# Pacing of the embedding gathers on the GpSimd queue: completion waits replaced by a small memset and a wait after each gather

A Trainium2 kernel in raw Bass, reviewed for correctness before it was run.

## The reference

~~~python
import numpy as np
import jax
import jax.numpy as jnp
def _softmax(x, axis=-1):
    return jax.nn.softmax(x, axis=axis)
def _gelu(x):
    return jax.nn.gelu(x, approximate=True)
def _silu(x):
    return jax.nn.silu(x)
def _sigmoid(x):
    return jax.nn.sigmoid(x)
def _layernorm(x, axis=-1, eps=1e-05):
    m = jnp.mean(x, axis=axis, keepdims=True)
    v = jnp.var(x, axis=axis, keepdims=True)
    return (x - m) / jnp.sqrt(v + eps)
def _scatter_add(tgt, idx, src, axis=0):
    return tgt.at[idx].add(src)
def _segment_sum(src, seg, n):
    return jax.ops.segment_sum(src, seg, n)
kernel_name = 'mk_rec_standalone_d1_rec_r8_9939aa'
def setup_inputs(seed: int=0):
    np.random.seed(seed)
    _w = jnp.asarray
    def _rec_inputs():
        import jax
        import jax.numpy as jnp
        _rk = jax.random.key(seed)
        r_x_dense = -0.00338568 + 1.0005 * jax.random.normal(jax.random.fold_in(_rk, 1), (1024, 13), jnp.float32)
        r_x_sparse = jnp.stack([jax.random.randint(jax.random.fold_in(jax.random.fold_in(_rk, 2), 0), (1024,), 6, 49999, jnp.int32), jax.random.randint(jax.random.fold_in(jax.random.fold_in(_rk, 2), 1), (1024,), 4, 49989, jnp.int32), jax.random.randint(jax.random.fold_in(jax.random.fold_in(_rk, 2), 2), (1024,), 0, 49999, jnp.int32), jax.random.randint(jax.random.fold_in(jax.random.fold_in(_rk, 2), 3), (1024,), 0, 49991, jnp.int32), jax.random.randint(jax.random.fold_in(jax.random.fold_in(_rk, 2), 4), (1024,), 1, 49996, jnp.int32), jax.random.randint(jax.random.fold_in(jax.random.fold_in(_rk, 2), 5), (1024,), 1, 6250, jnp.int32), jax.random.randint(jax.random.fold_in(jax.random.fold_in(_rk, 2), 6), (1024,), 0, 49994, jnp.int32), jax.random.randint(jax.random.fold_in(jax.random.fold_in(_rk, 2), 7), (1024,), 6, 49999, jnp.int32), jax.random.randint(jax.random.fold_in(jax.random.fold_in(_rk, 2), 8), (1024,), 0, 6250, jnp.int32), jax.random.randint(jax.random.fold_in(jax.random.fold_in(_rk, 2), 9), (1024,), 5, 49999, jnp.int32), jax.random.randint(jax.random.fold_in(jax.random.fold_in(_rk, 2), 10), (1024,), 2, 49994, jnp.int32), jax.random.randint(jax.random.fold_in(jax.random.fold_in(_rk, 2), 11), (1024,), 5, 49997, jnp.int32), jax.random.randint(jax.random.fold_in(jax.random.fold_in(_rk, 2), 12), (1024,), 0, 49999, jnp.int32), jax.random.randint(jax.random.fold_in(jax.random.fold_in(_rk, 2), 13), (1024,), 1, 49998, jnp.int32), jax.random.randint(jax.random.fold_in(jax.random.fold_in(_rk, 2), 14), (1024,), 1, 49994, jnp.int32), jax.random.randint(jax.random.fold_in(jax.random.fold_in(_rk, 2), 15), (1024,), 2, 6250, jnp.int32), jax.random.randint(jax.random.fold_in(jax.random.fold_in(_rk, 2), 16), (1024,), 4, 49999, jnp.int32), jax.random.randint(jax.random.fold_in(jax.random.fold_in(_rk, 2), 17), (1024,), 0, 6250, jnp.int32), jax.random.randint(jax.random.fold_in(jax.random.fold_in(_rk, 2), 18), (1024,), 1, 49998, jnp.int32), jax.random.randint(jax.random.fold_in(jax.random.fold_in(_rk, 2), 19), (1024,), 1, 49998, jnp.int32), jax.random.randint(jax.random.fold_in(jax.random.fold_in(_rk, 2), 20), (1024,), 2, 49998, jnp.int32), jax.random.randint(jax.random.fold_in(jax.random.fold_in(_rk, 2), 21), (1024,), 2, 49995, jnp.int32), jax.random.randint(jax.random.fold_in(jax.random.fold_in(_rk, 2), 22), (1024,), 3, 49998, jnp.int32), jax.random.randint(jax.random.fold_in(jax.random.fold_in(_rk, 2), 23), (1024,), 2, 49997, jnp.int32), jax.random.randint(jax.random.fold_in(jax.random.fold_in(_rk, 2), 24), (1024,), 9, 6250, jnp.int32), jax.random.randint(jax.random.fold_in(jax.random.fold_in(_rk, 2), 25), (1024,), 2, 49993, jnp.int32)], axis=1)
        return (r_x_dense, r_x_sparse)
    r_x_dense, r_x_sparse = _rec_inputs()
    def _L0_rec_setup():
        import jax, jax.numpy as jnp
        import numpy as np
        N_DENSE = 13
        N_FIELDS = 26
        VOCAB = 6250
        K = 64
        BATCH = 2048
        HID = N_FIELDS * (N_FIELDS - 1) // 2 + N_FIELDS * K + N_DENSE
        key = jax.random.key(seed)
        ks = jax.random.split(key, 7)
        x_dense = jax.random.normal(ks[0], (BATCH, N_DENSE), dtype=jnp.float32)
        x_sparse = jax.random.randint(ks[1], (BATCH, N_FIELDS), 0, VOCAB)
        lim_e = np.sqrt(6.0 / (VOCAB + K))
        emb_tables = jax.random.uniform(ks[2], (N_FIELDS, VOCAB, K), minval=-lim_e, maxval=lim_e, dtype=jnp.float32)
        lim1 = np.sqrt(1.0 / HID)
        w1 = jax.random.uniform(ks[3], (HID, HID), minval=-lim1, maxval=lim1, dtype=jnp.float32)
        b1 = jax.random.uniform(ks[4], (HID,), minval=-lim1, maxval=lim1, dtype=jnp.float32)
        w2 = jax.random.uniform(ks[5], (HID, 1), minval=-lim1, maxval=lim1, dtype=jnp.float32)
        b2 = jax.random.uniform(ks[6], (1,), minval=-lim1, maxval=lim1, dtype=jnp.float32)
        return {'x_dense': x_dense, 'x_sparse': x_sparse, 'emb_tables': emb_tables, 'w1': w1, 'b1': b1, 'w2': w2, 'b2': b2}
    _L0_rec_all = _L0_rec_setup()
    _L0_rec_in = {k: v for k, v in _L0_rec_all.items() if k in ('emb_tables', 'w1', 'b1', 'w2', 'b2')}
    del _L0_rec_all
    return {'r_x_dense': r_x_dense, 'r_x_sparse': r_x_sparse, 'L0_rec_emb_tables': _L0_rec_in['emb_tables'], 'L0_rec_w1': _L0_rec_in['w1'], 'L0_rec_b1': _L0_rec_in['b1'], 'L0_rec_w2': _L0_rec_in['w2'], 'L0_rec_b2': _L0_rec_in['b2']}
def reference(r_x_dense, r_x_sparse, L0_rec_emb_tables, L0_rec_w1, L0_rec_b1, L0_rec_w2, L0_rec_b2):
    import jax
    import jax.numpy as jnp
    def _L0_rec_ref(x_dense, x_sparse, emb_tables, w1, b1, w2, b2):
        import jax, jax.numpy as jnp
        import numpy as np
        N_DENSE = 13
        N_FIELDS = 26
        VOCAB = 6250
        K = 64
        BATCH = 2048
        HID = N_FIELDS * (N_FIELDS - 1) // 2 + N_FIELDS * K + N_DENSE
        B = x_dense.shape[0]
        field_idx = jnp.arange(N_FIELDS)
        sparse_embed = emb_tables[field_idx[None, :], x_sparse]
        z = sparse_embed.reshape(B, N_FIELDS * K)
        gram = jnp.einsum('bik,bjk->bij', sparse_embed, sparse_embed)
        iu, ju = jnp.triu_indices(N_FIELDS, k=1)
        inner = gram[:, iu, ju]
        dnn_in = jnp.concatenate([x_dense, z, inner], axis=-1)
        h = jax.nn.relu(dnn_in @ w1 + b1)
        out = jax.nn.sigmoid(h @ w2 + b2)
        return out
    y = _L0_rec_ref(r_x_dense, r_x_sparse, L0_rec_emb_tables, L0_rec_w1, L0_rec_b1, L0_rec_w2, L0_rec_b2)
    return y
_drawn_inputs = setup_inputs
def setup_inputs(seed=0):
    import zlib
    import numpy as np
    out = dict(_drawn_inputs(seed))
    spreads = {}
    factors = {'r_x_dense': 5.385,
     'L0_rec_emb_tables': 8.0,
     'L0_rec_w1': 6.286,
     'L0_rec_b1': 8.0,
     'L0_rec_w2': 7.992}
    for name, (base, spread) in spreads.items():
        noise = np.random.default_rng([zlib.crc32(name.encode()), seed]).standard_normal(out[name].shape)
        drawn = base * np.exp(spread * noise) if base else spread * noise
        out[name] = jnp.asarray(drawn.astype(out[name].dtype))
    for name, factor in factors.items():
        out[name] = (out[name] * factor).astype(out[name].dtype)
    return out
~~~

## The kernel before

This version passed the check below.

~~~python
import concourse.bass as bass
from concourse import mybir
from contextlib import ExitStack
def product_interaction_mlp_kernel(nc, x_dense, x_sparse, emb, w1, b1, w2, b2, out):
    fp32 = mybir.dt.float32
    f32r = mybir.dt.float32r
    i32 = mybir.dt.int32
    ALU = mybir.AluOpType
    ACT = mybir.ActivationFunctionType
    AX = mybir.AxisListType
    P = 128
    BATCH, DENSE = x_dense.shape
    FIELDS, VOCAB, K = emb.shape
    HID = w1.shape[0]
    TILES = BATCH // P
    GROUP = 2
    PAIRS = FIELDS * (FIELDS - 1) // 2
    FP = FIELDS // 2
    TAIL = PAIRS + DENSE + 1
    TT = -(-TAIL // P)
    KT = FP + TT
    FIRST_PAIRS = (TT - 1) * P - DENSE - 1
    FULL = (TT - 1) * P
    HEAD = 64
    REST = PAIRS - FIRST_PAIRS - HEAD
    LOW_X = HEAD + REST
    LOW_W = slice(96, 96 + REST)
    SECOND = HEAD + 3 * REST
    PAIR_ROWS = HID - PAIRS
    HALVES = 2
    CW = [502, 500]
    HW = sum(CW)
    HSTEP = HID - HW
    CHUNKS = 4
    COL = [h * HSTEP + o for h in range(HALVES) for o in (0, CW[0])]
    WIDTH = CW * HALVES
    WIDE = 3
    EARLY_PAIRS = 2
    JOINT = [[((0,), 0, 1), ((1,), 0, 1)] + [((0, 1), k, 1) for k in range(1, FP)],
             [((2, 3), k, min(2, FP - k)) for k in range(0, FP, 2)]]
    RUNS = [[(1, [0], [0]), (0, [0], [0]), (1, [0], [1]), (0, [0], [1])]]
    RUNS += [[(1, [k], [0, 1]), (0, [k], [0, 1])] for k in (1, 2, 3)]
    RUNS += [[(0, [k], [0, 1]), (1, [k], [0, 1]), (1, [k + 1], [0, 1]), (0, [k + 1], [0, 1])] for k in (4, 6, 8)]
    RUNS += [[(0, [10], [0, 1]), (1, [10], [0, 1]), (1, [11, 12], [0, 1]), (0, [11, 12], [0, 1])]]
    CLOSE = 2
    BATCHES = [(0, 3), (3, 4), (7, 4), (11, FP - 11)]
    PARTS_OF = [(0, 7), (7, FP - 7)]
    QUAD = 32
    SIDES = 4
    APART = P // SIDES
    GB = 8
    GBANKS = APART // GB
    WARM_UP = 36
    XS = 4
    LEAD = 4
    AHEAD = 2.5
    SPREAD = 0.6
    TAIL_AFTER = {(1, 0, 9): [(0, 1)], (1, 0, 10): [(0, 0)], (2, 0, 4): [(1, 0)]}
    TURN, PIECES_OF, BATCH_OF = [], [], {}
    def add_turn(pair, h, ks, kind, tiles=None, pieces_of=None):
        TURN.append((ks, [3, 2] if h and pair == 0 else [2 * h, 2 * h + 1],
                     [GROUP * pair + b for b in (range(GROUP) if tiles is None else tiles)], kind))
        PIECES_OF.append(len(TURN) - 1 if pieces_of is None else pieces_of)
    for q, turns in enumerate(RUNS):
        for h, ks, tiles in turns:
            BATCH_OF[len(TURN)] = q
            add_turn(0, h, ks, "Z", tiles, len(TURN) - 2 if q == 0 and tiles == [1] else None)
    for pair in range(1, TILES // GROUP):
        for h in range(HALVES):
            split = pair == 1 and h == 0
            last = FP if split else KT
            for ks in [[k] for k in range(last - CLOSE)] + [list(range(last - CLOSE, last))]:
                add_turn(pair, h, ks, "Z" if split else "F")
                for tail_of in TAIL_AFTER.get((pair, h, ks[-1]), []):
                    add_turn(tail_of[0], tail_of[1], list(range(FP, KT)), "E")
    TURNS = len(TURN)
    PIECE = [(u, k) for u in range(TURNS) if PIECES_OF[u] == u for k in TURN[u][0]]
    PIECES = len(PIECE)
    FIRST_PIECE = [PIECE.index((PIECES_OF[u], TURN[u][0][0])) for u in range(TURNS)]
    FREE_AFTER = [max(v for v in range(TURNS) if PIECES_OF[v] == u) + 1 for u, _ in PIECE]
    LOADS = [(m, i) for m in range(PIECES) for i in range(2 if PIECE[m][1] == KT - 1 else 1)]
    FIRST_LOAD = [LOADS.index((m, 0)) for m in range(PIECES)] + [len(LOADS)]
    def sum_in(u, t, c):
        kind = TURN[u][3]
        if kind == "Z" and c == WIDE:
            return ("C", t, BATCH_OF[u])
        return (kind, t, c)
    def sums_of(u):
        _, cs, tiles, kind = TURN[u]
        return [sum_in(u, t, c) for c in cs for t in tiles]
    LAST_OF, FIRST_OF = {}, {}
    for u in range(TURNS):
        for s in sums_of(u):
            LAST_OF[s] = u
            FIRST_OF.setdefault(s, u)
    CLOSED = [s for u in range(TURNS) for s in sums_of(u) if LAST_OF[s] == u]
    SUMS = [s for s in CLOSED if s[0] in "EF"]
    ZSUMS = [s for s in CLOSED if s[0] == "Z" or s[0] == "C" and s[2] == 0]
    ADDED = [s for s in CLOSED if s[0] == "E" or s[0] == "C" and s[2] > 0]
    SIGNALLED = [s for s in CLOSED if s != sums_of(LAST_OF[s])[-1]]
    def kept(t, c):
        return GROUP * c + t % GROUP
    PLAN = {
        ('J', 0): [-0.8, 1.0, 2.1, 5.1, 6.1, 8.9, 10.6, 13.1, 14.6, 17.1, 18.6, 20.1, 20.9, 22.4],
        ('J', 1): [25.3, 25.8, 28.6, 29.9, 33.1, 35.0, 37.4],
        ('O', 0): [15.5, 23.8],
        ('G', 0): [24.7, 24.9, 25.5, 26.2],
        ('R', 0): [28.3],
        ('X', 0): [33.4],
        ('O', 1): [28.1, 29.8],
        ('G', 1): [31.6, 31.7, 31.7, 32.5],
        ('R', 1): [33.4],
        ('X', 1): [35.2],
        ('O', 2): [35.8, 38.3],
        ('G', 2): [40.4, 41.0, 41.2, 42.5],
        ('R', 2): [44.8],
        ('X', 2): [50.7],
        ('O', 3): [44.7, 45.2],
        ('G', 3): [48.2, 48.3, 49.5, 49.6],
        ('R', 3): [50.3],
        ('X', 3): [52.2],
        ('T', 4): [51.2, 51.6, 52.8, 54.2],
        ('O', 4): [53.8, 54.8],
        ('G', 4): [56.1, 56.3, 56.8, 56.9],
        ('R', 4): [58.3],
        ('X', 4): [66.5],
        ('T', 5): [53.5, 54.0, 54.1, 56.0],
        ('O', 5): [60.1, 60.5],
        ('G', 5): [63.9, 64.4, 64.5, 65.5],
        ('R', 5): [65.9],
        ('X', 5): [67.2],
        ('T', 6): [77.4, 77.9, 81.6, 82.0],
        ('O', 6): [86.3, 87.2],
        ('G', 6): [88.7, 88.7, 88.8, 89.1],
        ('R', 6): [90.5],
        ('X', 6): [93.5],
        ('T', 7): [73.6, 73.8, 77.5, 80.1],
        ('O', 7): [91.0, 92.4],
        ('G', 7): [94.7, 95.4, 95.7, 95.7],
        ('R', 7): [96.4],
        ('X', 7): [97.5],
    }
    WARM = []
    KINDS = "JTOGRXW"
    plan = [(int(10 * u + 0.5), KINDS.index(kind), t, q, kind)
            for (kind, t), places in PLAN.items() for q, u in enumerate(places)]
    plan += [(int(10 * u + 0.5), KINDS.index("W"), i, n, "W") for i, (u, n) in enumerate(WARM)]
    EARLY, LATE, WITHIN = {}, {}, {}
    for u, _, t, q, kind in sorted(plan):
        (EARLY if u % 10 < 5 else LATE).setdefault(u // 10, []).append((kind, t, q))
        if u % 10 >= 8:
            WITHIN.setdefault(u // 10 + 1, []).append((kind, t, q))
    FIRST = -1
    ORDER = [e for u in range(FIRST, TURNS) for e in EARLY.get(u, []) + LATE.get(u, [])]
    UNIT = {e: u for u in range(FIRST, TURNS) for e in EARLY.get(u, []) + LATE.get(u, [])}
    def count(kinds, event):
        return sum(e[0] in kinds for e in ORDER[:ORDER.index(event) + 1])
    def between(u):
        return [e for e in EARLY.get(u, []) + LATE.get(u, []) if e not in WITHIN.get(u + 1, [])]
    BANKS = 8
    SEATS = [[] for _ in range(BANKS)]
    SEAT = {}
    def sit(who, b):
        for n in (b, b + 1) if who[0] == "G" else (b,):
            SEATS[n].append(who)
        SEAT[who] = b
    wide_turns = len(BATCH_OF)
    seen = {}
    for u in range(FIRST, TURNS):
        sides = [6, 7] if u < wide_turns else [4, 5, 6, 7]
        here = [s for s in sums_of(u) if FIRST_OF[s] == u] if u >= 0 else []
        for who in here + WITHIN.get(u, []) + between(u):
            kind, t, c = who
            if kind in "OR":
                continue
            if kind == "Z":
                b = GROUP * c + t % GROUP
            elif kind == "F":
                b = GROUP * (c % 2) + t % GROUP
            elif kind == "G":
                b = min(sides[::2], key=lambda n: max(seen.get(n, n - BANKS), seen.get(n + 1, n + 1 - BANKS)))
                seen[b + 1] = len(SEAT) + 1
            else:
                b = min(sides, key=lambda n: seen.get(n, n - BANKS))
            sit(who, b)
            seen[b] = len(SEAT)
    def seated_before(who):
        out = []
        for seats in SEATS:
            n = seats.index(who) if who in seats else 0
            if n and seats[n - 1] not in out:
                out.append(seats[n - 1])
        return out
    def slices_of(event):
        kind, t, q = event
        if kind == "J":
            tiles, first, n = JOINT[t][q]
            return [(b, k) for b in tiles for k in range(first, first + n)]
        first, n = BATCHES[q]
        return [(t, k) for k in range(first, first + n)]
    def slices_event(t, k):
        if t < GROUP * EARLY_PAIRS:
            return next(("J", t // GROUP, q) for q, (tiles, first, n) in enumerate(JOINT[t // GROUP])
                        if t in tiles and first <= k < first + n)
        return next(("T", t, q) for q, (first, n) in enumerate(BATCHES) if first <= k < first + n)
    GATHERS = [(b, f) for pair in range(EARLY_PAIRS) for tiles, first, n in JOINT[pair]
               for k in range(first, first + n) for b in tiles for f in (2 * k, 2 * k + 1)]
    GATHERS += [(t, f) for t in range(GROUP * EARLY_PAIRS, TILES) for f in range(FIELDS)]
    GATE, due = {}, TURNS
    for t, f in reversed(GATHERS):
        due = min(due - SPREAD, UNIT[slices_event(t, f // 2)] - AHEAD)
        GATE[(t, f)] = int(due)
    def placed(q, s):
        quad = (APART * s + GB * q) // QUAD
        m0 = GB * q % QUAD
        return slice(QUAD * quad, QUAD * (quad + 1)), slice(m0, m0 + GB)
    SPL = 6
    RAW = 4
    def turns_before(m):
        return FREE_AFTER[m - SPL] if m >= SPL else 0
    def by_act(t):
        return (0, 1, 2) if t < 4 else (0, 2)
    def act_banks(t, q):
        return sum(len(by_act(b)) for b in range(t)) + sum(g <= q for g in by_act(t))
    def dve_banks(t, q):
        return GBANKS * t + q + 1 - act_banks(t, q)
    ACT_COPIES = (0, 1, 2, 3)
    two = "p a s f b -> p f (a s) b"
    sorted_rows = "p (a s b) -> p s a b"
    emb_rows = emb.rearrange("f v k -> (f v) k")
    def row_of(i):
        return sum(FIELDS - 1 - m for m in range(i))
    with ExitStack() as ctx:
        def sb(name, shape, dt):
            return ctx.enter_context(nc.sbuf_tensor(name, shape, dt))
        def sem(name):
            return ctx.enter_context(nc.semaphore(name))
        idx = sb("idx", [P, TILES, FIELDS], i32)
        ident = sb("ident", [P, P], fp32)
        dense = sb("dense", [P, TILES, DENSE], fp32)
        w2b = sb("w2b", [P, HALVES, HW], fp32)
        b2b = sb("b2b", [TILES, 1], fp32)
        z = sb("z", [P, 2, FIELDS * K], fp32)
        x_hi = sb("x_hi", [P, XS, KT, P], f32r)
        x_lo = sb("x_lo", [P, XS, KT, P], f32r)
        pair_u = sb("pair_u", [P, APART // 2, SIDES, QUAD, 2], f32r)
        pair_v = sb("pair_v", [P, APART // 2, SIDES, QUAD, 2], f32r)
        gram = sb("gram", [P, QUAD, FIELDS], fp32)
        square = sb("square", [P, FIELDS, QUAD], fp32)
        wrap = gram[:].bitcast(i32).rearrange("p (t m) f -> p t (m f)", t=QUAD)[:, 0:TILES, :]
        base = square[:].bitcast(i32).rearrange("p f m -> p (f m)").rearrange("p (t f) -> p t f", f=FIELDS)[:, 0:TILES, :]
        tail = sb("tail", [P, (TT + 1) * P], fp32)
        tail_head = tail[:, FULL:FULL + 3 * HEAD].rearrange("p (c h) -> p c h", c=3)
        tail_rest = tail[:, FULL + 3 * HEAD:FULL + 3 * HEAD + 3 * REST].rearrange("p (c r) -> p c r", c=3)
        w_raw = sb("w_raw", [P, RAW, HW], fp32)
        w_hi = sb("w_hi", [P, SPL, HW], f32r)
        w_lo = sb("w_lo", [P, SPL, HW], f32r)
        zpart = sb("zpart", [P, GROUP * CHUNKS, CW[0]], fp32)
        weighed = sb("weighed", [P, CW[0]], mybir.dt.bfloat16)
        parts = sb("parts", [P, TILES * CHUNKS], fp32)
        logits = sb("logits", [P, TILES], fp32)
        y = sb("y", [TILES, P], fp32)
        early = sb("early", [P, 1], fp32)
        ps = ctx.enter_context(nc.psum_tensor("ps", [P, BANKS, 512], fp32))
        idx_in = sem("idx_in")
        idx_rest = sem("idx_rest")
        dense_in = sem("dense_in")
        w2_in = sem("w2_in")
        b2_in = sem("b2_in")
        w_in = [sem(f"w_in{j}") for j in range(RAW)]
        base_done = sem("base_done")
        ident_zero = sem("ident_zero")
        ident_done = sem("ident_done")
        idx_step = sem("idx_step")
        idx_done = sem("idx_done")
        w2_zero = sem("w2_zero")
        gathered_j = [[sem(f"gathered_j{p}_{q}") for q in range(len(JOINT[p]))] for p in range(EARLY_PAIRS)]
        gathered = [[sem(f"gathered{z}_{q}") for q in range(len(BATCHES))] for z in range(2)]
        transposed = sem("transposed")
        x_hi_done = sem("x_hi_done")
        x_lo_done = sem("x_lo_done")
        pairs_act = sem("pairs_act")
        pairs_dve = sem("pairs_dve")
        gram_made = sem("gram_made")
        gram_act = sem("gram_act")
        gram_dve = sem("gram_dve")
        pad_zero = sem("pad_zero")
        turned = sem("turned")
        tail_done = sem("tail_done")
        w_hi_done = sem("w_hi_done")
        w_lo_done = sem("w_lo_done")
        w_used = sem("w_used")
        sum_made = sem("sum_made")
        zpart_done = sem("zpart_done")
        added = sem("added")
        weighed_done = sem("weighed_done")
        sum_done = sem("sum_done")
        y_made = sem("y_made")
        y_done = sem("y_done")
        out_done = sem("out_done")
        block = ctx.enter_context(nc.Block())
        def ahead(u):
            return [m for m in range(2, PIECES) if max(PIECE[m][0] - LEAD, turns_before(m) - 1, 0) == u]
        def bank(event):
            return ps[:, SEAT[event], :]
        def transfers(n):
            m, i = LOADS[n]
            return {FP: 4, KT - 1: 7 if i else 2}.get(PIECE[m][1], 1)
        def wanted(t, q, s):
            b = SEAT[("G", t, q)]
            of = ps[QUAD * s:QUAD * (s + 1), b:b + 2, :].rearrange("p n (m c) -> p (n m) c", c=P)
            of = of[:, :, QUAD * s:QUAD * (s + 1)].rearrange("p m (r k) -> p m r k", r=2)
            rows, at = placed(q, s)
            return gram[rows, at, :].rearrange("p m (k r) -> p m r k", r=2), of[:, :, :, 0:FP]
        def raw_count(m):
            return 16 * sum(transfers(i) for i in range(m % RAW, m + 1, RAW))
        def raw(n):
            return w_raw[0:SECOND if LOADS[n][1] else P, n % RAW, :]
        def high_of(n):
            m, i = LOADS[n]
            return w_lo[0:SECOND, m % SPL, :] if i else w_hi[:, m % SPL, :]
        def sum_ended(engine, s):
            if s in SIGNALLED:
                engine.wait_ge(sum_made, SIGNALLED.index(s) + 1)
            else:
                engine.wait_ge(w_used, LAST_OF[s] + 1)
        @block.sync
        def _(sp):
            by_tile = x_sparse.rearrange("(t p) f -> p t f", p=P)
            sp.dma_start(idx[:, 0:GROUP, :], by_tile[:, 0:GROUP, :]).then_inc(idx_in, 16)
            def load(n):
                (m, i), slot = LOADS[n], n % RAW
                u, k = PIECE[m]
                lo = min(COL[c] for c in TURN[u][1])
                cols = slice(lo, lo + HW)
                if n >= RAW:
                    sp.wait_ge(w_lo_done, n - RAW + 1)
                def put(at, first, count):
                    sp.dma_start(w_raw[at:at + count, slot, :], w1[first:first + count, cols]).then_inc(w_in[slot], 16)
                if k < FP:
                    put(0, DENSE + P * k, P)
                elif k == FP:
                    put(0, 0, DENSE)
                    sp.dma_start(w_raw[DENSE:DENSE + 1, slot, :], b1[cols].unsqueeze(0)).then_inc(w_in[slot], 16)
                    n = P - DENSE - 1
                    put(DENSE + 1, PAIR_ROWS, n // 16 * 16)
                    put(DENSE + 1 + n // 16 * 16, PAIR_ROWS + n // 16 * 16, n % 16)
                elif k < KT - 1:
                    put(0, PAIR_ROWS + P * (k - FP) - DENSE - 1, P)
                else:
                    put(0, PAIR_ROWS + FIRST_PAIRS, HEAD)
                    if i == 0:
                        put(HEAD, PAIR_ROWS + FIRST_PAIRS, HEAD)
                    else:
                        for c in range(3):
                            at = HEAD + REST * c
                            put(at, HID - REST, 16)
                            put(at + 16, HID - REST + 16, REST - 16)
            load(0)
            sp.dma_start(idx[:, GROUP:TILES, :], by_tile[:, GROUP:TILES, :]).then_inc(idx_rest, 16)
            for n in range(1, 6):
                load(n)
            for n in range(6, len(LOADS)):
                if n == 26:
                    sp.wait_ge(w2_zero, 1)
                    for h in range(HALVES):
                        o = 2 if h else 0
                        sp.dma_start(w2b[:, h, o:HW],
                                     w2[h * HSTEP + o:h * HSTEP + HW, :].rearrange("n o -> o n")
                                     .broadcast_to([P, HW - o])).then_inc(w2_in, 16)
                    sp.dma_start(b2b[:], b2.unsqueeze(0).broadcast_to([TILES, 1])).then_inc(b2_in, 16)
                if n == 14:
                    for b in range(2):
                        for s in range(SIDES):
                            sp.dma_start(dense[APART * s + b:APART * (s + 1):2, :, :],
                                         x_dense.rearrange("(t a s b) d -> s b a t d", a=APART // 2, s=SIDES, b=2)[s, b]
                                         ).then_inc(dense_in, 16)
                load(n)
            sp.wait_ge(y_done, 1)
            sp.dma_start(out.rearrange("(t p) o -> t (p o)", p=P), y[:]).then_inc(out_done, 16)
            sp.wait_ge(out_done, 16)
        @block.gpsimd
        def _(pool):
            nc.gpsimd.iota(base[:], pattern=[[0, TILES], [VOCAB, FIELDS]], base=0,
                           channel_multiplier=0).then_inc(base_done, 1)
            nc.gpsimd.memset(ident[:], 0.0).then_inc(ident_zero, 1)
            pool.wait_ge(ident_zero, 1)
            nc.gpsimd.affine_select(out=ident[:], in_=ident[:], compare_op=ALU.not_equal, fill=1.0, base=0,
                                    pattern=[[-1, P]], channel_multiplier=1).then_inc(ident_done, 1)
            def landed(n):
                t, f = GATHERS[n]
                event = slices_event(t, f // 2)
                if t < GROUP * EARLY_PAIRS:
                    done, earlier = gathered_j[event[1]][event[2]], 0
                else:
                    done, earlier = gathered[t % 2][event[2]], 2 * BATCHES[event[2]][1] * (t // GROUP - EARLY_PAIRS)
                mine = sum(1 for b, g in GATHERS[:n + 1] if slices_event(b, g // 2) == event)
                pool.wait_ge(done, 16 * (earlier + mine))
            def gather(t, k, done):
                for f in (2 * k, 2 * k + 1):
                    n = GATHERS.index((t, f))
                    if GATE[(t, f)] > 0:
                        pool.wait_ge(w_used, GATE[(t, f)])
                    if n and n % 4 == 0:
                        landed(n - 1)
                    pool.indirect_dma_start(
                        out=z[:, t % 2, K * f:K * (f + 1)], out_offset=None, in_=emb_rows,
                        in_offset=bass.IndirectOffsetOnAxis(ap=idx[:, t, f:f + 1], axis=0),
                    ).then_inc(done, 16)
            pool.wait_ge(idx_done, 1)
            for pair in range(EARLY_PAIRS):
                if pair == 1:
                    pool.wait_ge(idx_done, 2)
                for q, (tiles, first, n) in enumerate(JOINT[pair]):
                    if pair:
                        pool.wait_ge(transposed, count("JTX", slices_event(tiles[-1] - GROUP, first + n - 1)))
                    for k in range(first, first + n):
                        for t in tiles:
                            gather(t, k, gathered_j[pair][q])
            for t in range(GROUP * EARLY_PAIRS, TILES):
                for q, (first, n) in enumerate(BATCHES):
                    pool.wait_ge(transposed, count("JTX", slices_event(t - GROUP, first + n - 1)))
                    for k in range(first, first + n):
                        gather(t, k, gathered[t % 2][q])
        @block.tensor
        def _(pe):
            def bank_free(who):
                for before in seated_before(who):
                    kind, t, q = before
                    if kind == "G" and q in by_act(t):
                        pe.wait_ge(gram_act, act_banks(t, q))
                    elif kind == "G":
                        pe.wait_ge(gram_dve, dve_banks(t, q))
                    elif kind in "JTX":
                        pe.wait_ge(x_lo_done, count("JTX", before))
                    elif kind == "Z" or kind == "C" and q == 0:
                        pe.wait_ge(zpart_done, ZSUMS.index(before) + 1)
                    elif kind in "CE":
                        pe.wait_ge(added, ADDED.index(before) + 1)
                    elif kind == "F":
                        pe.wait_ge(weighed_done, SUMS.index(before) + 1)
            def keep_warm(t, n):
                bank_free(("W", t, n))
                for _ in range(n):
                    nc.tensor.matmul(bank(("W", t, n))[:, 0:P], ident[:], ident[:], start=True, stop=True)
            def transpose_z(event):
                kind, t, q = event
                slices = slices_of(event)
                if kind == "J":
                    pe.wait_ge(gathered_j[t][q], 16 * 2 * len(slices))
                else:
                    pe.wait_ge(gathered[t % 2][q], 16 * 2 * len(slices) * (t // GROUP - EARLY_PAIRS + 1))
                bank_free(event)
                for j, (b, k) in enumerate(slices):
                    last = nc.tensor.transpose(bank(event)[:, P * j:P * (j + 1)],
                                               z[:, b % 2, P * k:P * (k + 1)], ident[:])
                last.then_inc(transposed, 1)
            def pair_products(t, q):
                if q == 0:
                    if t == 0:
                        pe.wait_ge(pad_zero, 1)
                    pe.wait_ge(pairs_act, len(PARTS_OF) * (t + 1))
                    pe.wait_ge(pairs_dve, len(PARTS_OF) * (t + 1))
                bank_free(("G", t, q))
                for g in range(GB):
                    row, b = GB * q + g, SEAT[("G", t, q)] + g // 4
                    last = nc.tensor.matmul(
                        ps[:, b, P * (g % 4):P * (g % 4 + 1)],
                        pair_u[:, row // 2, :, :, row % 2].rearrange("p s f -> p (s f)"),
                        pair_v[:, row // 2, :, :, row % 2].rearrange("p s f -> p (s f)"), start=True, stop=True)
                last.then_inc(gram_made, 1)
            def transpose_tail(t):
                pe.wait_ge(tail_done, t + 1)
                bank_free(("X", t, 0))
                for j in range(TT + 1):
                    last = nc.tensor.transpose(bank(("X", t, 0))[:, P * j:P * (j + 1)].rearrange(sorted_rows, s=SIDES, b=2),
                                               tail[:, P * j:P * (j + 1)], ident[:])
                last.then_inc(transposed, 1)
            def multiply(m):
                ks, cs, tiles, kind = TURN[m]
                lo = min(COL[c] for c in cs)
                def wait_x(done, t, k):
                    if k < FP and k == slices_of(slices_event(t, k))[0][1]:
                        pe.wait_ge(done, count("JTX", slices_event(t, k)))
                    if k == FP:
                        pe.wait_ge(done, count("JTX", ("X", t, 0)))
                def into(c, t):
                    return ps[:, SEAT[sum_in(m, t, c)], 0:WIDTH[c]]
                def of_w(w, c, k):
                    slot, at = (FIRST_PIECE[m] + ks.index(k)) % SPL, COL[c] - lo
                    return w[0:SECOND if k == KT - 1 and w is w_lo else P, slot, at:at + WIDTH[c]]
                def high_parts(c, t, k):
                    s = sum_in(m, t, c)
                    first = FIRST_OF[s] == m and k == ks[0]
                    if first:
                        bank_free(s)
                    wait_x(x_hi_done, t, k)
                    hi = x_hi[:, t % XS, k, :]
                    nc.tensor.matmul(into(c, t), hi, of_w(w_hi, c, k), start=first, stop=False)
                    if k < KT - 1:
                        nc.tensor.matmul(into(c, t), hi, of_w(w_lo, c, k), start=False, stop=False)
                def low_part(c, t, k):
                    s = sum_in(m, t, c)
                    end = LAST_OF[s] == m and k == ks[-1]
                    wait_x(x_lo_done, t, k)
                    if k < KT - 1:
                        low, by = x_lo[:, t % XS, k, :], of_w(w_hi, c, k)
                    else:
                        low, by = x_lo[0:SECOND, t % XS, k, :], of_w(w_lo, c, k)
                    last = nc.tensor.matmul(into(c, t), low, by, start=False, stop=end)
                    if end and s in SIGNALLED:
                        last.then_inc(sum_made, 1)
                    return last
                pe.wait_ge(w_hi_done, FIRST_LOAD[FIRST_PIECE[m] + len(ks)])
                pe.wait_ge(w_lo_done, FIRST_LOAD[FIRST_PIECE[m] + len(ks)])
                if LAST_OF[sums_of(m)[0]] == m or LAST_OF[sums_of(m)[-1]] == m:
                    for c in cs:
                        for t in tiles:
                            for k in ks:
                                high_parts(c, t, k)
                                last = low_part(c, t, k)
                        if c == cs[0]:
                            work_within(m)
                else:
                    for c in cs:
                        for t in tiles:
                            high_parts(c, t, ks[0])
                    work_within(m)
                    for c in cs:
                        for t in tiles:
                            last = low_part(c, t, ks[0])
                last.then_inc(w_used, 1)
            PARTS = {"J": lambda t, q: transpose_z(("J", t, q)), "T": lambda t, q: transpose_z(("T", t, q)),
                     "G": pair_products, "R": lambda t, q: None,
                     "X": lambda t, _: transpose_tail(t), "O": lambda t, q: None, "W": keep_warm}
            def work_within(u):
                for kind, t, q in WITHIN.get(u, []):
                    PARTS[kind](t, q)
            pe.wait_ge(ident_done, 1)
            for _ in range(WARM_UP):
                nc.tensor.matmul(ps[:, BANKS - 1, 0:P], ident[:], ident[:], start=True, stop=True)
            for u in range(FIRST, TURNS):
                if u >= 0:
                    multiply(u)
                for kind, t, q in between(u):
                    PARTS[kind](t, q)
            pe.wait_ge(sum_done, 1)
            nc.tensor.transpose(ps[0:TILES, BANKS - 1, 0:P], logits[:], ident[:]).then_inc(y_made, 1)
        @block.scalar
        def _(act):
            def split_piece(m):
                if turns_before(m):
                    act.wait_ge(w_used, turns_before(m))
                for n in range(FIRST_LOAD[m], FIRST_LOAD[m + 1]):
                    act.wait_ge(w_in[n % RAW], raw_count(n))
                    nc.scalar.copy(high_of(n), raw(n)).then_inc(w_hi_done, 1)
            def high_z(event):
                kind, t, _ = event
                slices = slices_of(event)
                act.wait_ge(transposed, count("JTX", event))
                (t, k), n = slices[0], slices[-1][1] - slices[0][1] + 1
                b = len(slices) // n
                nc.scalar.copy(x_hi[:, t % XS:t % XS + b, k:k + n, :],
                               bank(event)[:, 0:b * n * P].rearrange("p (t k b) -> p t k b", t=b, b=P)
                               ).then_inc(x_hi_done, 1)
            def pair_operands(t, q):
                first, n = PARTS_OF[q]
                if q == 0 and t >= 1:
                    act.wait_ge(gram_made, GBANKS * t)
                act.wait_ge(x_hi_done, count("JTX", slices_event(t, first + n - 1)))
                for par in range(2):
                    high = x_hi[K * par:K * (par + 1), t % XS, first:first + n, :].rearrange(
                        "p f (g b) -> p f g b", b=2)
                    at = QUAD // 2 * par + first
                    nc.scalar.copy(pair_u[0:K, :, :, at:at + n, :].rearrange(two), high)
                    if t in ACT_COPIES:
                        nc.scalar.copy(pair_v[K:2 * K, :, :, at:at + n, :].rearrange(two), high)
                    last = nc.scalar.mul(pair_v[0:K, :, :, at:at + n, :].rearrange(two),
                                         high.bitcast(fp32), 0.5)
                last.then_inc(pairs_act, 1)
            def read_pairs(t, q):
                if q in by_act(t):
                    if q == by_act(t)[0] and t >= 1:
                        act.wait_ge(turned, t)
                    act.wait_ge(gram_made, GBANKS * t + q + 1)
                    for s in range(SIDES):
                        to, of = wanted(t, q, s)
                        last = nc.scalar.copy(to, of)
                    last.then_inc(gram_act, 1)
            def high_tail(t):
                act.wait_ge(transposed, count("JTX", ("X", t, 0)))
                nc.scalar.copy(x_hi[:, t % XS, FP:KT, :].rearrange("p k b -> p (k b)"),
                               bank(("X", t, 0))[:, 0:TT * P])
                nc.scalar.copy(x_lo[:, t % XS, KT - 1, :], bank(("X", t, 0))[:, TT * P:(TT + 1) * P]
                               ).then_inc(x_hi_done, 1)
            def keep_z_part(s):
                kind, t, c = s
                c = WIDE if kind == "C" else c
                sum_ended(act, s)
                if kind == "Z" and t >= GROUP:
                    act.wait_ge(weighed_done, SUMS.index(("E", t - GROUP, c)) + 1)
                nc.scalar.copy(zpart[:, kept(t, c), 0:WIDTH[c]], ps[:, SEAT[s], 0:WIDTH[c]]
                               ).then_inc(zpart_done, 1)
            PARTS = {"J": lambda t, q: high_z(("J", t, q)), "T": lambda t, q: high_z(("T", t, q)),
                     "O": pair_operands, "G": read_pairs, "R": lambda t, q: None,
                     "W": lambda t, q: None,
                     "X": lambda t, _: high_tail(t)}
            act.wait_ge(ident_done, 1)
            nc.scalar.activation(early[:], ident[:, 0:1], ACT.Sigmoid)
            for m in range(2):
                split_piece(m)
            for u in range(FIRST, TURNS):
                for s in ZSUMS:
                    if LAST_OF[s] == u:
                        keep_z_part(s)
                for kind, t, q in EARLY.get(u, []):
                    PARTS[kind](t, q)
                for m in ahead(u):
                    split_piece(m)
                for kind, t, q in LATE.get(u, []):
                    PARTS[kind](t, q)
            act.wait_ge(b2_in, 16)
            act.wait_ge(y_made, 1)
            nc.scalar.activation(y[:], ps[0:TILES, BANKS - 1, 0:P], ACT.Sigmoid, bias=b2b[:]).then_inc(y_done, 1)
        @block.vector
        def _(dve):
            def make_rows(tiles, loaded, step):
                dve.wait_ge(loaded, 16)
                i, w = idx[:, tiles, :], wrap[:, tiles, :]
                nc.vector.tensor_scalar(w, i, 0, VOCAB, ALU.is_lt, ALU.mult).then_inc(idx_step, 1)
                dve.wait_ge(idx_step, step + 1)
                nc.vector.tensor_tensor(i, i, w, ALU.add).then_inc(idx_step, 1)
                dve.wait_ge(idx_step, step + 2)
                nc.vector.tensor_scalar(i, i, VOCAB - 1, 0, ALU.min, ALU.max).then_inc(idx_step, 1)
                dve.wait_ge(idx_step, step + 3)
                dve.wait_ge(base_done, 1)
                nc.vector.tensor_tensor(i, i, base[:, tiles, :], ALU.add).then_inc(idx_done, 1)
            make_rows(slice(0, GROUP), idx_in, 0)
            nc.vector.memset(tail[:, FULL + P + SECOND:], 0.0)
            nc.vector.memset(tail[:, DENSE:DENSE + 1], 1.0)
            nc.vector.memset(w2b[:, 1, 0:2], 0.0).then_inc(w2_zero, 1)
            def split_piece(m):
                for n in range(FIRST_LOAD[m], FIRST_LOAD[m + 1]):
                    dve.wait_ge(w_hi_done, n + 1)
                    high, low = high_of(n), w_lo[:, m % SPL, :]
                    if PIECE[m][1] == KT - 1:
                        at = LOW_W if LOADS[n][1] else slice(HEAD, P)
                        high, low = high[at, :], high[at, :]
                    else:
                        at = slice(0, P)
                    nc.vector.tensor_tensor(low, raw(n)[at, :], high, ALU.subtract).then_inc(w_lo_done, 1)
            def low_z(event):
                kind, t, _ = event
                slices = slices_of(event)
                dve.wait_ge(x_hi_done, count("JTX", event))
                (t, k), n = slices[0], slices[-1][1] - slices[0][1] + 1
                b = len(slices) // n
                nc.vector.tensor_tensor(x_lo[:, t % XS:t % XS + b, k:k + n, :],
                                        bank(event)[:, 0:b * n * P].rearrange("p (t k b) -> p t k b", t=b, b=P),
                                        x_hi[:, t % XS:t % XS + b, k:k + n, :],
                                        ALU.subtract).then_inc(x_lo_done, 1)
            def pair_operands(t, q):
                first, n = PARTS_OF[q]
                if q == 0 and t >= 1:
                    dve.wait_ge(gram_made, GBANKS * t)
                dve.wait_ge(x_lo_done, count("JTX", slices_event(t, first + n - 1)))
                for par in range(2):
                    at = QUAD // 2 * par + first
                    for pairs, x in ((pair_u, x_lo), (pair_v, x_hi))[0:1 if t in ACT_COPIES else 2]:
                        last = nc.vector.tensor_copy(
                            pairs[K:2 * K, :, :, at:at + n, :].rearrange("p a s f b -> p (a s) f b"),
                            x[K * par:K * (par + 1), t % XS, first:first + n, :].rearrange(
                                "p f (g b) -> p g f b", b=2))
                last.then_inc(pairs_dve, 1)
            def read_pairs(t, q):
                if q not in by_act(t):
                    if t >= 1:
                        dve.wait_ge(turned, t)
                    dve.wait_ge(gram_made, GBANKS * t + q + 1)
                    for s in range(SIDES):
                        to, of = wanted(t, q, s)
                        last = nc.vector.tensor_copy(to, of)
                    last.then_inc(gram_dve, 1)
            def make_tail(t):
                if t == 0:
                    dve.wait_ge(dense_in, 16 * 2 * SIDES)
                dve.wait_ge(gram_act, act_banks(t, GBANKS - 1))
                dve.wait_ge(gram_dve, dve_banks(t, GBANKS - 1))
                nc.vector.transpose(square[:].rearrange("p j (k r) -> p j r k", r=2),
                                    gram[:].rearrange("p (r m) j -> p j r m", r=2)).then_inc(turned, 1)
                if t >= 1:
                    dve.wait_ge(transposed, count("JTX", ("X", t - 1, 0)))
                nc.vector.tensor_copy(tail[:, 0:DENSE], dense[:, t, :])
                dve.wait_ge(turned, t + 1)
                for i in range(FIELDS - 1):
                    for lo, hi in ((0, FIRST_PAIRS), (FIRST_PAIRS, PAIRS - REST), (PAIRS - REST, PAIRS)):
                        first, end = max(lo, row_of(i)), min(hi, row_of(i + 1))
                        if first >= end:
                            continue
                        j, n = i + 1 + first - row_of(i), end - first
                        right, below = square[:, i, j:j + n], square[:, j:j + n, i]
                        if lo == 0:
                            to = tail[:, DENSE + 1 + first:DENSE + 1 + end]
                        else:
                            right = right.unsqueeze(1).broadcast_to([P, 3, n])
                            below = below.unsqueeze(1).broadcast_to([P, 3, n])
                            to = (tail_rest if hi == PAIRS else tail_head)[:, :, first - lo:end - lo]
                        last = nc.vector.tensor_tensor(to, right, below, ALU.add)
                last.then_inc(tail_done, 1)
            def low_tail(t):
                dve.wait_ge(x_hi_done, count("JTX", ("X", t, 0)))
                nc.vector.tensor_tensor(x_lo[:, t % XS, FP:KT - 1, :].rearrange("p k b -> p (k b)"),
                                        bank(("X", t, 0))[:, 0:FULL],
                                        x_hi[:, t % XS, FP:KT - 1, :].rearrange("p k b -> p (k b)"),
                                        ALU.subtract)
                last = x_lo[0:LOW_X, t % XS, KT - 1, :]
                nc.vector.tensor_tensor(last, bank(("X", t, 0))[0:LOW_X, TT * P:(TT + 1) * P], last,
                                        ALU.subtract).then_inc(x_lo_done, 1)
            def add_kept(s):
                kind, t, c = s
                c = WIDE if kind == "C" else c
                whole = zpart[:, kept(t, c), 0:WIDTH[c]]
                if kind == "C" and s[2] > 1 or kind == "E" and c == WIDE:
                    before = ("C", t, (s[2] if kind == "C" else len(RUNS)) - 1)
                    dve.wait_ge(added, ADDED.index(before) + 1)
                else:
                    dve.wait_ge(zpart_done, ZSUMS.index(("C", t, 0) if kind == "C" else ("Z", t, c)) + 1)
                sum_ended(dve, s)
                nc.vector.tensor_tensor(whole, ps[:, SEAT[s], 0:WIDTH[c]], whole, ALU.add).then_inc(added, 1)
                return whole
            def second_layer(s):
                kind, t, c = s
                n = SUMS.index(s)
                if n == 0:
                    dve.wait_ge(w2_in, 32)
                if kind == "E":
                    acc = add_kept(s)
                    dve.wait_ge(added, ADDED.index(s) + 1)
                else:
                    acc = ps[:, SEAT[s], 0:WIDTH[c]]
                    sum_ended(dve, s)
                if n:
                    dve.wait_ge(weighed_done, n)
                at = CW[0] * (c % 2)
                nc.vector.scalar_tensor_tensor(
                    out=weighed[:, 0:WIDTH[c]], in0=acc, scalar=0.0,
                    in1=w2b[:, c // 2, at:at + WIDTH[c]], op0=ALU.max, op1=ALU.mult,
                    accum_out=parts[:, CHUNKS * t + c:CHUNKS * t + c + 1]).then_inc(weighed_done, 1)
            PARTS = {"J": lambda t, q: low_z(("J", t, q)), "T": lambda t, q: low_z(("T", t, q)),
                     "O": pair_operands, "G": read_pairs, "R": lambda t, _: make_tail(t),
                     "W": lambda t, q: None,
                     "X": lambda t, _: low_tail(t)}
            split_piece(0)
            for pairs in (pair_u, pair_v):
                pads = pairs[:].bitcast(fp32).rearrange("p a s (r k) b -> p (a s) r (k b)", r=2)
                last = nc.vector.memset(pads[:, :, :, 2 * FP:], 0.0)
            last.then_inc(pad_zero, 1)
            split_piece(1)
            make_rows(slice(GROUP, TILES), idx_rest, 3)
            for u in range(FIRST, TURNS):
                for s in CLOSED:
                    if LAST_OF[s] == u and s in SUMS:
                        second_layer(s)
                    elif LAST_OF[s] == u and s in ADDED:
                        add_kept(s)
                for kind, t, q in EARLY.get(u, []):
                    PARTS[kind](t, q)
                for m in ahead(u):
                    split_piece(m)
                for kind, t, q in LATE.get(u, []):
                    PARTS[kind](t, q)
            dve.wait_ge(weighed_done, len(SUMS))
            nc.vector.tensor_reduce(out=logits[:], in_=parts[:].rearrange("p (t c) -> p t c", c=CHUNKS),
                                    axis=AX.X, op=ALU.add).then_inc(sum_done, 1)
_INS = ['r_x_dense', 'r_x_sparse', 'L0_rec_emb_tables', 'L0_rec_w1', 'L0_rec_b1', 'L0_rec_w2', 'L0_rec_b2']
_OUTS = [((1024, 1), 'float32')]
def kernel(**inputs):
    import numpy as _np
    import concourse.bacc as _bacc
    from concourse import mybir as _mybir
    from concourse.bass_utils import run_bass_kernel_spmd as _run
    nc = _bacc.Bacc("TRN2", target_bir_lowering=False, num_devices=1)
    arrays, args = {}, []
    for name in _INS:
        a = _np.ascontiguousarray(inputs[name])
        arrays[f"in_{name}_dram"] = a
        args.append(nc.dram_tensor(f"in_{name}_dram", a.shape, _mybir.dt.from_np(a.dtype), kind="ExternalInput").ap())
    for i, (shape, dtype) in enumerate(_OUTS):
        dt = _mybir.dt.from_np(_np.dtype(dtype))
        args.append(nc.dram_tensor(f"out_{i}_dram", shape, dt, kind="ExternalOutput").ap())
    product_interaction_mlp_kernel(nc, *args)
    r = _run(nc, [arrays], core_ids=[0])
    return r.results[0]["out_0_dram"]
~~~

## The change

The kernel gathers 208 embedding slices through indirect DMAs issued from GpSimd, while the sync queue streams weights over the same DMA engines. The earlier version held the gathers back by waiting, at every fourth one, until the previous gather had landed. This version spaces them on the issuing side instead: each gather is followed by a one-column memset into a scratch tile, and GpSimd waits for that memset before it goes on. The queue then no longer stalls on DMA completion latency, and the gates on `w_used` and `transposed` stay as they were.

~~~diff
--- before.py
+++ after.py
@@ -260,8 +260,9 @@
         parts = sb("parts", [P, TILES * CHUNKS], fp32)
         logits = sb("logits", [P, TILES], fp32)
         y = sb("y", [TILES, P], fp32)
         early = sb("early", [P, 1], fp32)
+        pause = sb("pause", [P, 1], fp32)
         ps = ctx.enter_context(nc.psum_tensor("ps", [P, BANKS, 512], fp32))
         idx_in = sem("idx_in")
         idx_rest = sem("idx_rest")
         dense_in = sem("dense_in")
@@ -297,8 +298,9 @@
         sum_done = sem("sum_done")
         y_made = sem("y_made")
         y_done = sem("y_done")
         out_done = sem("out_done")
+        paused = sem("paused")
         block = ctx.enter_context(nc.Block())
         def ahead(u):
             return [m for m in range(2, PIECES) if max(PIECE[m][0] - LEAD, turns_before(m) - 1, 0) == u]
         def bank(event):
@@ -386,28 +388,18 @@
             nc.gpsimd.memset(ident[:], 0.0).then_inc(ident_zero, 1)
             pool.wait_ge(ident_zero, 1)
             nc.gpsimd.affine_select(out=ident[:], in_=ident[:], compare_op=ALU.not_equal, fill=1.0, base=0,
                                     pattern=[[-1, P]], channel_multiplier=1).then_inc(ident_done, 1)
-            def landed(n):
-                t, f = GATHERS[n]
-                event = slices_event(t, f // 2)
-                if t < GROUP * EARLY_PAIRS:
-                    done, earlier = gathered_j[event[1]][event[2]], 0
-                else:
-                    done, earlier = gathered[t % 2][event[2]], 2 * BATCHES[event[2]][1] * (t // GROUP - EARLY_PAIRS)
-                mine = sum(1 for b, g in GATHERS[:n + 1] if slices_event(b, g // 2) == event)
-                pool.wait_ge(done, 16 * (earlier + mine))
             def gather(t, k, done):
                 for f in (2 * k, 2 * k + 1):
-                    n = GATHERS.index((t, f))
                     if GATE[(t, f)] > 0:
                         pool.wait_ge(w_used, GATE[(t, f)])
-                    if n and n % 4 == 0:
-                        landed(n - 1)
                     pool.indirect_dma_start(
                         out=z[:, t % 2, K * f:K * (f + 1)], out_offset=None, in_=emb_rows,
                         in_offset=bass.IndirectOffsetOnAxis(ap=idx[:, t, f:f + 1], axis=0),
                     ).then_inc(done, 16)
+                    nc.gpsimd.memset(pause[:], 0.0).then_inc(paused, 1)
+                    pool.wait_ge(paused, GATHERS.index((t, f)) + 1)
             pool.wait_ge(idx_done, 1)
             for pair in range(EARLY_PAIRS):
                 if pair == 1:
                     pool.wait_ge(idx_done, 2)
~~~

## The check

The check is the build for the chip, then a run in the instruction-level simulator with its race detector on. The run must end, and the outputs must be finite and agree with the reference within bounds. The ways it can end:

A. it passes
B. a data race: two accesses to the same memory (SBUF, PSUM or DRAM) that nothing orders, a PSUM bank conflict among them
C. a semaphore race: a wait that different increments can meet, or an increment or clear that is not ordered with a wait and can change what the wait sees
D. deadlock or hang: instructions wait on each other for ever, whether the build finds the cycle, the simulator stops, or the run times out
E. NaN or inf turns up in an output or on the way
F. wrong values: finite, but they differ from the reference by more than the check allows
G. a read of memory that was never written or still holds another tile's data, or an access out of bounds
H. the build refuses the kernel: no space, an operand or instruction that the hardware rules do not allow, or a check of the builder such as low-precision accumulation
I. the chip stops the program with an error

## The review, before the run

The compute engines' code and all gather addresses are unchanged. The question is whether the removed `landed` waits carried any ordering that nothing else carries, and whether the new scratch tile and semaphore are sound.

**Count on `paused`.** Each gather does `memset(pause[:], 0.0).then_inc(paused, 1)` and then `wait_ge(paused, GATHERS.index((t, f)) + 1)`. This is right only if issue order equals list order.
- Pairs 0 and 1 are listed by pair, `JOINT` entry, `k`, tile, `f`. The issue loops nest the same way, giving 52 + 52.
- Tiles 4 to 7 are listed with `f` from 0 to 25. `BATCHES` = (0,3), (3,4), (7,4), (11,2) covers `k` from 0 to 12 in order, giving 4 × 26 = 104.
- The total is 208 and every `(t, f)` is unique, so the nth wait asks for exactly n increments. Only this memset increments `paused`. No wait is out of reach and no other increment can meet it.

**`pause`.** GpSimd is the only writer and nothing reads it. Successive memsets are separated by the wait, so there is no write-after-write race.

**Reuse of `z`.** Tile t+2 overwrites the slot of tile t. The guard is still `pool.wait_ge(transposed, count("JTX", slices_event(...)))`. PE raises `transposed` only after waiting for the full count of that event's gathers and reading the slices.
- Pair 1, q = 0 covers k = 0 and 1 and waits for the event holding (1, 1). The k = 0 events come earlier in PE order.
- Tile 6 waits for ("T", 4, q), and tile 7 for ("T", 5, q).

Both the write-after-read and the write-after-write order therefore survive without `landed`.

**Gather semaphores.** `gathered_j` has one semaphore per event, and PE waits for `16 * 2 * len(slices)`. `gathered[t % 2][q]` is shared by tiles t and t+2. The second tile's increments can start only after PE has passed the first tile's full wait and raised `transposed`. Intermediate waits on DMA counts are gone, which removes waits and adds none.

**Index reads.** Pair 0 reads `idx[:, 0:2]` after `idx_done` reaches 1. The second `make_rows` writes `idx[:, 2:8]`, and pair 1 waits for 2. The bytes are disjoint.

**Deadlock.** The new wait depends only on the preceding memset of the same queue. The old waits on DMA completion are removed, so the wait graph gains no cycle. `GATE` is unchanged.

**Space.** The tensors total about 211,972 bytes per partition before the change. The Trainium skill's SBUF page leaves about 208 KiB usable. Rounding every tensor to 128 bytes gives 212,736, and `pause` brings it to 212,864. With 32-byte rounding there is more room, and it fits. About 67 named semaphores are in use, against the 256 on the core, of which some are reserved.

**Operands.** A [128, 1] fp32 memset in SBUF on GpSimd is legal. The function uses no name that was deleted with `landed`.

**Numerics.** Products, splits and accumulation groups are untouched.

**Least trust: the lost bound on gathers in flight.** Before, the queue drained to the last gather at every fourth. Now all 52 gathers of pair 0 can be issued together, since working `GATE` backwards with `SPREAD` 0.6 leaves them without a positive gate. The Trainium skill's page on debugging hangs warns of overflowing the descriptor carveout on the Pool queue.

A gather of 128 rows costs about 8 + 1 descriptors per engine and side, so 52 cost 468. A 16 KiB carveout over 16 partitions gives about 1,024 sixteen-byte entries per engine. Pair 1 is held by `transposed` event by event, so the backlog does not grow to 104. It should fit.

Chances: A 87%, B 3%, C 2%, D 3%, E 0.5%, F 1%, G 0.5%, H 2.5%, I 0.5%.

Forecast: A

## The result

The version passed the check. It also gave the right result on a Trainium2 chip.

## An earlier try

An earlier version of this change failed with a semaphore race:

~~~text
SemaphoreRace: Pool (I-434) waits for semaphore $115 gathered_j0_0 >= 16, which can be met by Pool (I-428) (incremented it to 16) and also by Pool (I-431) (incremented it to 32): on hardware the wait may pass after either.
~~~

From that version to this one:

~~~diff
--- before.py
+++ after.py
@@ -261,6 +261,7 @@
         logits = sb("logits", [P, TILES], fp32)
         y = sb("y", [TILES, P], fp32)
         early = sb("early", [P, 1], fp32)
+        pause = sb("pause", [P, 1], fp32)
         ps = ctx.enter_context(nc.psum_tensor("ps", [P, BANKS, 512], fp32))
         idx_in = sem("idx_in")
         idx_rest = sem("idx_rest")
@@ -298,6 +299,7 @@
         y_made = sem("y_made")
         y_done = sem("y_done")
         out_done = sem("out_done")
+        paused = sem("paused")
         block = ctx.enter_context(nc.Block())
         def ahead(u):
             return [m for m in range(2, PIECES) if max(PIECE[m][0] - LEAD, turns_before(m) - 1, 0) == u]
@@ -387,26 +389,16 @@
             pool.wait_ge(ident_zero, 1)
             nc.gpsimd.affine_select(out=ident[:], in_=ident[:], compare_op=ALU.not_equal, fill=1.0, base=0,
                                     pattern=[[-1, P]], channel_multiplier=1).then_inc(ident_done, 1)
-            def landed(n):
-                t, f = GATHERS[n]
-                event = slices_event(t, f // 2)
-                if t < GROUP * EARLY_PAIRS:
-                    done, earlier = gathered_j[event[1]][event[2]], 0
-                else:
-                    done, earlier = gathered[t % 2][event[2]], 2 * BATCHES[event[2]][1] * (t // GROUP - EARLY_PAIRS)
-                mine = sum(1 for b, g in GATHERS[:n + 1] if slices_event(b, g // 2) == event)
-                pool.wait_ge(done, 16 * (earlier + mine))
             def gather(t, k, done):
                 for f in (2 * k, 2 * k + 1):
-                    n = GATHERS.index((t, f))
                     if GATE[(t, f)] > 0:
                         pool.wait_ge(w_used, GATE[(t, f)])
-                    if n >= 2:
-                        landed(n - 2)
                     pool.indirect_dma_start(
                         out=z[:, t % 2, K * f:K * (f + 1)], out_offset=None, in_=emb_rows,
                         in_offset=bass.IndirectOffsetOnAxis(ap=idx[:, t, f:f + 1], axis=0),
                     ).then_inc(done, 16)
+                    nc.gpsimd.memset(pause[:], 0.0).then_inc(paused, 1)
+                    pool.wait_ge(paused, GATHERS.index((t, f)) + 1)
             pool.wait_ge(idx_done, 1)
             for pair in range(EARLY_PAIRS):
                 if pair == 1:
~~~

## Which parts matter

Each of these was run through the same check:

- the change without its part at lines 390 to 405 (from `def landed(n):`) of the kernel before: passed the check
- the change without its part at lines 410 to 410 (from `pool.wait_ge(idx_done, 1)`) of the kernel before: passed the check

## Why

The version passes because the removed waits carried no ordering that the gathers needed, and the wait that replaces them has an exact count.

**What the removed waits did.** `landed(n - 1)` made GpSimd wait on a gather semaphore at every fourth gather. Its count covered every gather issued so far on that semaphore, so no other increment could meet it. The run that keeps the `landed` code beside the new pause passed. The run with neither `landed` nor pause also passed. Under this check, then, neither the old waits nor the pause is needed.

**What orders `z`.** Tile t+2 writes the half of `z` that tile t used. GpSimd first does `pool.wait_ge(transposed, count("JTX", slices_event(...)))`. For a J or T event PE raises `transposed` only after its own wait on the gathers and its reads of `z`; the X events also raise it, and the count includes them in PE order. For pair 1, q = 0, the event waited for is ("J", 0, 2), and both k = 0 events stand earlier in PE order. This guard also bounds the backlog. `z` holds 2 × 26 slices, each refilled only after its previous gather was waited for, so at most 52 gathers are outstanding.

**What orders the gather semaphores.** PE asks for full counts: `16 * 2 * len(slices)` on `gathered_j`, multiplied by the turn of the slot on `gathered`. `gathered[t % 2][q]` gets its second set of increments only after `transposed` shows that PE has passed the first wait.

The earlier try shows how this breaks. There GpSimd called `landed(n - 2)`. `JOINT[0]` begins with `((0,), 0, 1)`, so `gathered_j0_0` is raised by just two gathers, (0, 0) and (0, 1). At n = 2 both are already issued and the wait asks for 16. The tool names both: "which can be met by Pool (I-428) (incremented it to 16) and also by Pool (I-431) (incremented it to 32)". The Trainium skill's DMA page gives the mechanism: two DMAs in flight on one semaphore add partial completions, so 16 does not show that the first has landed. Dropping that wait removes the race. The pause is not the cure, since the run without it passed too.

**What keeps `paused` right.** Each gather adds one increment, and the wait asks for `GATHERS.index((t, f)) + 1`. List order equals issue order over 52 + 52 + 104 = 208 unique entries, so each wait asks for exactly the number of memsets issued. If the issue loops were reordered without the list, some wait would ask for more than had been issued. The memset that could raise the semaphore would stand behind that wait in the same queue, and GpSimd would stop (not run). A wait that asked for less than had been issued would leave the next memset of `pause` without a wait on the one before it (not run).

**Space.** The tensors sum to 211,972 bytes per partition, and `pause` adds 4. The build accepted it.

**Not settled.** No timing is shown, so whether a one-column memset spaces the gathers at all is open. No chip run is shown for the version without the pause. The descriptor capacity for 52 outstanding gathers was estimated, not measured.

## On a chip

A simulator pass leaves open whether up to 52 outstanding gathers fit the Pool queue's descriptor carveout, whose overflow the Trainium skill's page on debugging hangs lists as a cause of hangs. The one chip run reported gave the right result for this version. Nothing shown covers the unpaced version on a chip or any timing.

## The review in hindsight

The forecast was right. The step that decided it was asking whether `landed` carried an ordering that nothing else carries, then finding the answer in the `transposed` wait: "Both the write-after-read and the write-after-write order therefore survive without `landed`." The run with neither `landed` nor pause confirms this directly. The count of 208 and the remark that intermediate waits on DMA counts are gone were also to the point. The second names the class of wait on which the earlier try failed.

The backlog argument could have been shorter: 52 is the number of slices in `z`, which bounds it for all tiles.

## What to carry to other kernels

When waits on DMA completion are removed, look for the waits that still guard the reuse of the destination, the readers of the data and the counts on the semaphores, and work out how many DMAs can then be outstanding. When a wait's count comes from a list index, compare the list order with the order of the issuing loops.
